# A change to a kernel

A Trainium2 kernel in raw Bass. Each change is traced through the code before it is run; then its result is given, and at the end why.

## The inputs

From the reference program:

~~~python
kernel_name = 'mk_xattn_ffn_d2_seqx_r8_58e187'
~~~

The reference program's inputs, by name, type and shape:

~~~text
x: float32 [32, 64, 256]
ctx_1024: float32 [32, 64, 128]
L0_xattn_Wq: float32 [256, 256]
L0_xattn_bq: float32 [256]
L0_xattn_Wk: float32 [128, 256]
L0_xattn_bk: float32 [256]
L0_xattn_Wv: float32 [128, 256]
L0_xattn_bv: float32 [256]
L0_xattn_Wkv_dca: float32 [128, 512]
L0_xattn_bkv_dca: float32 [512]
L0_xattn_qn_w: float32 [16]
L0_xattn_qn_b: float32 [16]
L0_xattn_kn_w: float32 [16]
L0_xattn_kn_b: float32 [16]
L0_xattn_kn_dca_w: float32 [16]
L0_xattn_kn_dca_b: float32 [16]
L0_xattn_Wo: float32 [256, 256]
L0_xattn_bo: float32 [256]
L0_ffn_gate_w: float32 [256, 768]
L0_ffn_up_w: float32 [256, 768]
L0_ffn_down_w: float32 [768, 256]
L0_ffn_gate_scale: float32 [768]
L0_ffn_up_scale: float32 [768]
L0_ffn_down_scale: float32 [256]
L1_xattn_Wq: float32 [256, 2048]
L1_xattn_Wk: float32 [128, 2048]
L1_xattn_Wv: float32 [128, 2048]
L1_xattn_Wo: float32 [2048, 256]
L1_xattn_gq: float32 [128]
L1_xattn_gk: float32 [128]
L1_ffn_w_gating: float32 [2, 256, 1024]
L1_ffn_w_linear: float32 [1024, 256]
~~~

## The kernel

This version passes the check below. Parts that the changes do not touch are left out, as marked.

~~~python
from contextlib import ExitStack
import numpy as np
import concourse.bass as bass
from concourse import mybir
F32 = mybir.dt.float32
F32R = mybir.dt.float32r
BF16 = mybir.dt.bfloat16
F8 = mybir.dt.float8e4
U32 = mybir.dt.uint32
U16 = mybir.dt.uint16
ALU = mybir.AluOpType
ACT = mybir.ActivationFunctionType
AX = mybir.AxisListType
P = 128
B, S, D, CD = 32, 64, 256, 128
ROWS = B * S
NT = ROWS // P
KD = D // P
PER = P // S
H = 16
# ... lines 21 to 23 left out
MAIN = S - DCA
QK_EPS = 1e-6
SCALE0 = HD0 ** -0.5
PAD = 32
# ... lines 28 to 30 left out
J0 = I0 // P
GT = 4
GR = GT * P
NG = NT // GT
EARLY = {3: (0,), 4: (1,), 5: (2, 3)}
# ... lines 36 to 45 stand in the diff
W1_COLS = KD * H * DH + H * DH
W2_COLS = KD * 2 * I1 + J1 * D
W_CHUNK = 256
W0_CHUNKS = W0_COLS // W_CHUNK
W_PIECE = 1024
W_PIECES = W1_COLS // W_PIECE
NU = NP * NS
# ... lines 53 to 55 left out
def after(eng, sem, count):
    if isinstance(count, int) and count <= 0:
        return
    eng.wait_ge(sem, count)
def run_steps(eng, first, loop_first, loop_last, last, unroll, step):
    for i in range(first, loop_first):
        step(i, i % unroll)
    with eng.Fori(loop_first, loop_last - unroll + 1, unroll) as reg:
        for k in range(unroll):
# ... lines 65 to 81 stand in the diff
    for g in range(first, 1):
        for j in range(steps):
            step(g, j, j % 2)
    with eng.Fori(1, NG - 1, 1) as g:
        for j in range(steps):
# ... lines 87 to 93 left out
def live(i, n):
    return not isinstance(i, int) or 0 <= i < n
def build(nc, A, out):
    x_dram = A["x"].rearrange("b s d -> (b s) d").rearrange("(t p) d -> p t d", p=P)
    out_dram = out.rearrange("b s d -> (b s) d").rearrange("(t p) d -> p t d", p=P)
    ctx_rows = A["ctx_1024"].rearrange("b s d -> (b s) d")
    ctx_dram = ctx_rows.rearrange("(t p) d -> t p d", p=P)
    root = ExitStack()
    with root:
        def sb(stack, name, shape, dt=F32):
# ... lines 104 to 110 stand in the diff
        three_half = sb(root, "three_half", [P, 1])
        row_stats = sb(root, "row_stats", [P, NT, 2])
        row_bn = sb(root, "row_bn", [P, NT, 6])
        row_rstd = sb(root, "row_rstd", [P, NT, 1])
        row_u = sb(root, "row_u", [P, NT])
        row_v = sb(root, "row_v", [P, NT])
        rnd = sb(root, "rnd", [P, 2, W_CHUNK])
        gate_sc = sb(root, "gate_sc", [P, J0])
        up_sc = sb(root, "up_sc", [P, J0])
        down_sc = sb(root, "down_sc", [P, D])
        gq_gk = sb(root, "gq_gk", [P, 2])
        w2 = sb(root, "w2", [P, W2_COLS], BF16)
# ... lines 123 to 128 left out
        w1_hi = sb(root, "w1_hi", [P, W1_COLS], F32R)
        w1_lo = sb(root, "w1_lo", [P, W1_COLS], F32R)
        w1_q = [w[:, 0:KD * H * DH].rearrange("p (k n) -> p k n", k=KD) for w in (w1_hi, w1_lo)]
        w1_k = [w[:, KD * H * DH:W1_COLS] for w in (w1_hi, w1_lo)]
# ... lines 133 to 137 left out
        m_lo = sb(root, "m_lo", [P, H, D], F32R)
        c_xhat = sb(root, "c_xhat", [P, 2, D])
# ... lines 140 to 165 left out
        v_blk = sb(sa, "v_blk", [P, 2, PER, H // 2, 2 * HD0])
        prob = sb(sa, "prob", [P, 2, H, S])
# ... lines 168 to 174 left out
        xT_hi = sb(root, "xT_hi", [P, KD, ROWS], F32R)
        xT_lo = sb(root, "xT_lo", [P, KD, ROWS], F32R)
# ... lines 177 to 188 left out
        m_hi = sb(sm, "m_hi", [P, H, D], F32R)
        sv = ExitStack()
        wv_raw = w1_raw[:, 0:H * DH].rearrange("p (h n) -> p h n", h=H)
        wo_raw = w1_raw[:, H * DH:H * (DH + D)].rearrange("p (h n) -> p h n", h=H)
        wvT = sb(sv, "wvT", [P, 4, CD])
# ... lines 194 to 206 stand in the diff
        sums = sb(sc, "sums", [P, 2, 2 * HC])
        half1 = sb(sc, "half1", [P, 2 * HC])
        rstd1 = sb(sc, "rstd1", [P, 2, 2 * HC])
        tmp1 = sb(sc, "tmp1", [P, 2 * HC])
        pr = sb(sc, "pr", [P, 2, HC, S])
# ... lines 212 to 220 stand in the diff
        sm.close()
        sd = ExitStack()
        xT8 = sb(sd, "xT8", [P, KD, ROWS], F8)
        d_xhat = sb(sd, "d_xhat", [P, 2, D])
        gate_b = sb(sd, "gate_b", [P, 2, GR], BF16)
# ... lines 226 to 263 left out
        gate_done, up_done, down_done = sem("gate_done"), sem("up_done"), sem("down_done")
        silu_ready, hid_ready, hid_hi_ready, hid_lo_ready = sem("silu_ready"), sem("hid_ready"), sem("hid_hi_ready"), sem("hid_lo_ready")
        f_scaled, f_updated = sem("f_scaled"), sem("f_updated")
        piece_in = [sem(f"piece_in{n}") for n in range(W_PIECES)]
        w2_magic, w2_added, w2_ready = sem("w2_magic"), sem("w2_added"), sem("w2_ready")
# ... lines 269 to 274 stand in the diff
        k_done, k_sq_ready, k_sum_ready, k_scaled = sem("k_done"), sem("k_sq_ready"), sem("k_sum_ready"), sem("k_scaled")
# ... lines 276 to 283 stand in the diff
        z_done, z_hi_ready, z_lo_ready, out_done, c_updated = [
            sem(n) for n in ("z_done", "z_hi_ready", "z_lo_ready", "out_done", "c_updated")]
        d_xhat_ready, dT_done, dT_ready = sem("d_xhat_ready"), sem("dT_done"), sem("dT_ready")
        d_gate_done, d_up_done, d_down_done = sem("d_gate_done"), sem("d_up_done"), sem("d_down_done")
        gate_b_ready, gelu_ready, up_b_ready, hid_b_ready, hid8_ready = [
# ... lines 289 to 291 left out
        k_bank = (bank[1], bank[7])
        block = root.enter_context(nc.Block())
# ... lines 294 to 296 left out
        BIAS_DMAS = 4 + PER * (4 + 2 + 4)
        RS_N = 6 + GUESS_N + NEWT_N
        def clip_u(n):
            return min(n, NU) if isinstance(n, int) else n
        def clip(n):
            return min(n, NT) if isinstance(n, int) else n
        def newton_steps(eng, done, base, y, half, tmp, first=0, last=NEWT_N):
            for n in range(first, last, 4):
                if n:
                    eng.wait_ge(done, base + n)
                eng.tensor_tensor(tmp, y, y, ALU.mult).then_inc(done, 1)
                eng.wait_ge(done, base + n + 1)
                eng.tensor_tensor(tmp, tmp, half, ALU.mult).then_inc(done, 1)
                eng.wait_ge(done, base + n + 2)
                eng.tensor_tensor(tmp, three_half[:, :].to_broadcast(tmp.shape), tmp, ALU.subtract).then_inc(done, 1)
                eng.wait_ge(done, base + n + 3)
                eng.tensor_tensor(y, y, tmp, ALU.mult).then_inc(done, 1)
        def first_guess(eng, done, base, half, var_sum, scale, eps, y):
            eng.tensor_scalar(half, var_sum, scale * 0.5, eps * 0.5, ALU.mult, ALU.add).then_inc(done, 1)
            eng.tensor_scalar(y, var_sum, scale, eps, ALU.mult, ALU.add).then_inc(done, 1)
            eng.wait_ge(done, base + 2)
            eng.tensor_scalar(y.bitcast(U32), y.bitcast(U32), 1, None, ALU.logical_shift_right).then_inc(done, 1)
            eng.wait_ge(done, base + 3)
            eng.tensor_scalar(y.bitcast(U32), y.bitcast(U32), -1.0, RSQRT_MAGIC, ALU.mult, ALU.add).then_inc(done, 1)
        def weights_in(eng, g, j):
            u, chunks = J0 * g + j, W_PIECE // W_CHUNK
            if isinstance(g, int):
                if u % chunks == 0:
                    eng.wait_ge(piece_in[u // chunks], 2 * 16)
# ... lines 326 to 358 left out
        def _(sp):
# ... lines 360 to 399 left out
            sp.dma_start(up_sc[:, :], A["L0_ffn_up_scale"].rearrange("(j p) -> p j", p=P),
                         allow_slow_non_contiguous=True).then_inc(sc_in, 16)
            sp.dma_start(down_sc[:, :], A["L0_ffn_down_scale"].partition_broadcast(P)).then_inc(sc_in, 16)
            def step(i, k):
                t = i + 1
                if live(t, NT) and live(t - 2, NT):
                    sp.wait_ge(xT_done, t - 1)
                    sp.dma_start(a_ctx[:, (k + 1) % 2, :], ctx_dram[t]).then_inc(ctx_in[(k + 1) % 2], 16)
            run_steps(sp, A_FIRST, A_LOOP0, A_LOOP1, A_LAST, 2, step)
            sp.wait_ge(x_updated, NT)
# ... lines 410 to 412 left out
            for piece in range(W_PIECES):
                cols = slice(piece * W_PIECE, (piece + 1) * W_PIECE)
                half = slice(piece % 2 * W_PIECE, (piece % 2 + 1) * W_PIECE)
                sp.dma_start(w1_raw[:, cols], wide[piece // 2][:, half]).then_inc(piece_in[piece], 16)
                if piece < 2 * KD:
                    sp.dma_start(w2_raw[:, cols], gu[piece]).then_inc(piece_in[piece], 16)
                else:
                    js = slice((piece - 2 * KD) * J1 // 2, (piece - 2 * KD + 1) * J1 // 2)
                    sp.dma_start(w2_raw[:, cols].rearrange("p (j n) -> p j n", n=D), down[:, js, :]).then_inc(piece_in[piece], 16)
            sp.wait_ge(w1_lo_ready, H * DH // W_CHUNK)
            sp.dma_start(wv_raw, A["L1_xattn_Wv"].rearrange("p (h n) -> p h n", h=H)).then_inc(wvo_in, 16)
            for half in range(2):
                hs = slice(half * H // 2, (half + 1) * H // 2)
                sp.wait_ge(w1_lo_ready, (H * DH + (half + 1) * H // 2 * D) // W_CHUNK)
                sp.dma_start(wo_raw[:, hs, :], A["L1_xattn_Wo"].rearrange("(h p) n -> p h n", p=P)[:, hs, :]).then_inc(wvo_in, 16)
            for n, name in enumerate(("gq", "gk")):
                sp.dma_start(gq_gk[:, n:n + 1], A["L1_xattn_" + name].rearrange("(p n) -> p n", n=1)).then_inc(g_in, 16)
            sp.wait_ge(m_lo_ready, H // 2)
# ... lines 431 to 436 stand in the diff
                sp.wait_ge(cT_done, p - 1)
                sp.wait_ge(ctx_split, p - 1)
                load(p, p % 2)
            for g in range(NG):
                rows = slice(GT * g, GT * (g + 1))
                sp.wait_ge(d_updated, GT * (g + 1))
                sp.dma_start(out_dram[:, rows, :], x_sb[:, rows, :]).then_inc(stored, 16)
            sp.wait_ge(stored, NG * 16)
        @block.gpsimd
        def _(pool):
            pool.memset(ident[:, :], 0.0).then_inc(consts, 1)
            pool.memset(ones_col[:, :], 1.0).then_inc(consts, 1)
            pool.memset(three_half[:, :], 1.5).then_inc(consts, 1)
            pool.wait_ge(consts, 3)
            pool.affine_select(out=ident[:, :], in_=ident[:, :], compare_op=ALU.not_equal, fill=1.0,
# ... lines 452 to 458 left out
            def step(i, k):
                par, nxt = k % 2, (k + 1) % 2
                t = i + 1
                if live(t, NT):
                    pool.wait_ge(xhat_ready, t + 1)
                    pool.tensor_tensor(x_sb[:, t, :], x_sb[:, t, :], bo_bc[:, :], ALU.add).then_inc(x_biased, 1)
                t = i
                if live(t, NT):
                    pool.wait_ge(scaled, t + 1)
                    after(pool, t_done, t - 1)
                    for s in range(2):
                        heads = qk_norm[:, s * H:(s + 1) * H, :]
                        pool.tensor_tensor(heads, heads, ln_w[:, s, :].unsqueeze(1).to_broadcast([P, H, HD0]),
                                           ALU.mult).then_inc(affine, 1)
                    for s in range(2):
                        pool.wait_ge(affine, AFF_N * t + 1 + s)
                        pool.tensor_tensor(
                            qk_pad[:, par, s, :, :, 0:HD0].rearrange("p c g d -> p g c d"),
                            qk_norm[:, s * H:(s + 1) * H, :].rearrange("p (g c) d -> p g c d", g=GRP),
                            ln_b[:, s, :].unsqueeze(1).unsqueeze(1).to_broadcast([P, GRP, NCH, HD0]),
                            ALU.add).then_inc(affine, 1)
                c = i
                if live(c, W0_CHUNKS):
                    pool.wait_ge(magic_steps, 2 * c + 2)
                    cols = bass.ds(c * W_CHUNK, W_CHUNK)
                    magic = rnd[:, par, :]
                    pool.tensor_tensor(w0_raw[:, cols], w0_raw[:, cols], magic, ALU.add).then_inc(w0_steps, 1)
                    pool.wait_ge(w0_steps, 2 * c + 1)
                    pool.tensor_tensor(w0[:, cols], w0_raw[:, cols], magic, ALU.subtract).then_inc(w0_steps, 1)
                t = i - 1
                if live(t, NT):
                    pool.wait_ge(inv_ready, t + 1)
                    for seg, (lo, hi) in enumerate(((0, MAIN), (MAIN, S))):
                        pool.tensor_tensor(prob[:, nxt, :, lo:hi], prob[:, nxt, :, lo:hi],
                                           sinv[:, nxt, seg, :].unsqueeze(2).to_broadcast([P, H, hi - lo]), ALU.mult).then_inc(prob_ready, 1)
# ... lines 494 to 498 left out
            def step(g, j, par):
                u = J0 * g + j
                cols = bass.ds(u * W_CHUNK, W_CHUNK)
                pool.wait_ge(w2_magic, 2 * (u + 1))
                pool.tensor_tensor(w2_raw[:, cols], w2_raw[:, cols], rnd[:, par, :], ALU.add).then_inc(w2_added, 1)
                pool.wait_ge(w2_added, u + 1)
                pool.tensor_tensor(w2[:, cols], w2_raw[:, cols], rnd[:, par, :], ALU.subtract).then_inc(w2_ready, 1)
# ... lines 506 to 513 stand in the diff
                if live(u, NU):
                    pool.wait_ge(p_shifted, u + 1)
                    pool.wait_ge(newton1, NEWT_N * i)
                    pool.tensor_tensor(pr[:, par, :, :], pr[:, par, :, :],
                                       rstd1[:, 1 - par, HC:2 * HC].unsqueeze(2).to_broadcast([P, HC, S]), ALU.mult).then_inc(p_scaled, 1)
# ... lines 519 to 528 stand in the diff
            dve.wait_ge(x_first, 16)
            for t in range(GT):
                dve.bn_stats(row_bn[:, t, :], x_sb[:, t, :]).then_inc(row_steps, 1)
            def centre(base, views, sums):
                n = len(views)
                for view, total in zip(views, sums):
                    dve.tensor_reduce(total, view, AX.X, ALU.add).then_inc(centred, 1)
                dve.wait_ge(centred, base + n)
                dve.tensor_scalar(qk_mean[:, :], qk_mean[:, :], 1.0 / HD0, None, ALU.mult).then_inc(centred, 1)
                if n > 1:
                    dve.tensor_scalar(qk_half[:, :], qk_half[:, :], 1.0 / HD0, None, ALU.mult).then_inc(centred, 1)
                dve.wait_ge(centred, base + n + (2 if n > 1 else 1))
                for view, total in zip(views, sums):
                    dve.tensor_tensor(view, view, total.unsqueeze(2).to_broadcast(view.shape), ALU.subtract).then_inc(centred, 1)
# ... lines 543 to 550 left out
            dve.tensor_tensor(wkv_lo[:, :, 0, :].rearrange("p s (h d) -> p s h d", d=HD0), main,
                              wkv_hi[:, :, 0, :].bitcast(F32).rearrange("p s (h d) -> p s h d", d=HD0), ALU.subtract).then_inc(w_lo_ready, 1)
            dve.tensor_tensor(wkv_lo[:, :, 1, :], wraw[:, 2 * D:4 * D].rearrange("p (s n) -> p s n", s=2),
                              wkv_hi[:, :, 1, :].bitcast(F32), ALU.subtract).then_inc(w_lo_ready, 1)
            dve.tensor_tensor(wq_lo[:, :, :], wraw[:, 4 * D:6 * D].rearrange("p (k n) -> p k n", k=KD),
                              wq_hi[:, :, :].bitcast(F32), ALU.subtract).then_inc(w_lo_ready, 1)
            dve.wait_ge(zeros, 4)
            def normalised(t, k):
                after(dve, xT_done, t - 1)
                dve.tensor_scalar(a_xhat[:, k, :], x_sb[:, t, :], row_stats[:, t, 0:1], row_rstd[:, t, :],
                                  ALU.subtract, ALU.mult).then_inc(xhat_ready, 1)
            normalised(0, 0)
            def step(i, k):
                par, nxt = k % 2, (k + 1) % 2
                t = i - 1
                if live(t, NT):
                    dve.wait_ge(max_ready, 4 * (t + 1))
                    after(dve, pt_done, t - 1)
                    for c in range(2):
                        half = bank[5 + c][:, :].rearrange("p (h s) -> p h s", s=S)
                        hh = slice(c * H // 2, (c + 1) * H // 2)
# ... lines 572 to 582 left out
                if live(t, NT):
# ... lines 584 to 587 left out
                    for seg, (lo, hi) in enumerate(((0, MAIN), (MAIN, S))):
                        for cp in range(2):
                            keys = bank[0][:, D:D + P].rearrange("p (b s) -> p b s", b=PER)[:, :, lo:hi]
# ... lines 591 to 624 left out
                if live(t, NT):
                    dve.wait_ge(v_done, t + 1)
                    after(dve, o_done, t - 1)
                    for b in range(PER):
                        for odd in range(2):
                            half = slice(odd * S, (odd + 1) * S)
# ... lines 631 to 651 left out
                if live(t, NT):
                    dve.wait_ge(s_group, GRP * (t + 1))
                    after(dve, shifted, 4 * t)
                    for c in range(2):
                        half = bank[5 + c][:, :].rearrange("p (h s) -> p h s", s=S)
                        hh = slice(c * H // 2, (c + 1) * H // 2)
# ... lines 658 to 667 left out
            def transposed_lo(t, k):
                dve.wait_ge(fT_hi, t + 1)
                cols = bass.ds(t * P, P)
# ... lines 671 to 675 left out
            def xhat_lo(t, k):
                dve.wait_ge(cxT_hi, t + 1)
                cols = bass.ds(t * P, P)
# ... lines 679 to 684 left out
            def step(g, j, par):
# ... lines 686 to 702 left out
                cols = bass.ds(u * W_CHUNK, W_CHUNK)
                weights_in(dve, g, j)
                dve.wait_ge(w1_hi_ready, u + 1)
                dve.tensor_tensor(w1_lo[:, cols], w1_raw[:, cols], w1_hi[:, cols].bitcast(F32), ALU.subtract).then_inc(w1_lo_ready, 1)
# ... lines 707 to 715 left out
            def group_output(g):
                for b in range(2):
# ... lines 718 to 721 left out
                    rows = x_sb[:, bass.ds(GT * g + 2 * b, 2), :]
                    dve.tensor_tensor(y_tmp[:, :, :], two, down_sc[:, :].unsqueeze(1).to_broadcast([P, 2, D]), ALU.mult).then_inc(f_scaled, 1)
                    dve.wait_ge(f_scaled, 2 * g + b + 1)
                    dve.tensor_tensor(rows, y_tmp[:, :, :], rows, ALU.add).then_inc(f_updated, 2)
# ... lines 726 to 731 left out
            for n in range(H // 2):
                dve.wait_ge(m_hi_ready, n + 1)
                dve.tensor_tensor(m_lo[:, 2 * n:2 * n + 2, :].rearrange("p h n -> p (h n)"), bank[1 + n % 2][:, :],
                                  m_hi[:, 2 * n:2 * n + 2, :].bitcast(F32).rearrange("p h n -> p (h n)"), ALU.subtract).then_inc(m_lo_ready, 1)
            dve.wait_ge(m_lo_ready, H // 2)
            dve.memset(sums[:, :, :], 1.0).then_inc(sums_set, 1)
            dve.wait_ge(sums_set, 1)
            dve.wait_ge(g_in, 2 * 16)
            dve.tensor_tensor(gk_q[:, :], gq_gk[:, 0:1], gq_gk[:, 1:2], ALU.mult).then_inc(g_ready, 1)
            for t in range(NT - GT, NT + 1):
                if t < NT:
                    xhat(t, t % 2, c_xhat)
                if t > NT - GT:
# ... lines 745 to 754 stand in the diff
                if live(u, NU):
                    dve.wait_ge(newton1, NEWT_N * (u + 1))
                    after(dve, kT_done, u - 1)
                    dve.tensor_tensor(k_sc[:, 1 - par, :, :], k_bank[1 - par][:, :].rearrange("p (h n) -> p h n", n=DH),
                                      rstd1[:, 1 - par, 0:HC].unsqueeze(2).to_broadcast([P, HC, DH]), ALU.mult).then_inc(k_scaled, 1)
                if live(i, NU):
                    dve.wait_ge(k_sq_ready, i + 1)
                    dve.tensor_reduce(sums[:, par, 0:HC], k_sq[:, :, :], AX.X, ALU.add).then_inc(k_sum_ready, 1)
                if live(i, NU + 1):
                    dve.wait_ge(k_sum_ready, clip_u(i + 1))
                    after(dve, q_sum_ready, i)
                    after(dve, p_scaled, i - 2)
# ... lines 767 to 807 stand in the diff
                dve.wait_ge(out_done, NS * (p + 1))
                tiles = bass.ds(2 * p, 2)
                dve.tensor_tensor(x_sb[:, tiles, :], bank[6][:, :].rearrange("p (a n) -> p a n", a=2), x_sb[:, tiles, :], ALU.add).then_inc(c_updated, 1)
# ... lines 811 to 817 stand in the diff
                after(dve, dT_done, t - 1)
                dve.tensor_scalar(d_xhat[:, k, :], x_sb[:, t, :], row_stats[:, t, 0:1], row_rstd[:, t, :],
                                  ALU.subtract, ALU.mult).then_inc(d_xhat_ready, 1)
            for t in range(GT):
# ... lines 822 to 831 left out
            def hidden8(u, par):
                dve.wait_ge(gelu_ready, u + 1)
                dve.tensor_tensor(hid_b[:, par, :], gelu_b[:, par, :], up_b[:, par, :], ALU.mult).then_inc(hid_b_ready, 1)
# ... lines 835 to 838 left out
                dve.tensor_scalar(h_magic_b[:, :], h_pow[:, :], E4M3_LEAST, E4M3_IN_BF16, ALU.max, ALU.mult).then_inc(h_steps, 1)
                dve.wait_ge(h_steps, 3 * u + 2)
                dve.tensor_tensor(h_sum[:, :], hid_b[:, par, :], h_magic_b[:, :], ALU.add).then_inc(h_steps, 1)
                dve.wait_ge(h_steps, 3 * u + 3)
                after(dve, d_down_done, u - 1)
                dve.tensor_tensor(hid8[:, par, :], h_sum[:, :], h_magic_b[:, :], ALU.subtract).then_inc(hid8_ready, 1)
            def group_output8(g):
                for b in range(2):
# ... lines 847 to 850 left out
                    rows = x_sb[:, bass.ds(GT * g + 2 * b, 2), :]
                    dve.tensor_copy(y_b[:, :, :], two).then_inc(d_rounded_y, 1)
                    dve.wait_ge(d_rounded_y, 2 * g + b + 1)
                    dve.tensor_tensor(rows, y_b[:, :, :], rows, ALU.add).then_inc(d_updated, 2)
# ... lines 855 to 858 left out
        def _(act):
# ... lines 860 to 865 left out
            def step(i, k):
                par, nxt = k % 2, (k + 1) % 2
                t = i + 1
                if live(t, NT):
# ... lines 870 to 872 left out
                    keys = bank[0][:, D:D + P].rearrange("p (b s) -> p b s", b=PER)
# ... lines 874 to 901 left out
                if live(t, NT):
                    act.wait_ge(pt_done, t + 1)
                    after(act, o_done, t)
                    for s in range(2):
                        act.activation(probT[:, 4 * s:4 * s + 4, :].rearrange("p c n -> p (c n)"), bank[3 + s][:, :], ACT.Copy).then_inc(pt_evac, 1)
            run_steps(act, A_FIRST, A_LOOP0, A_LOOP1, A_LAST, 2, step)
            def transposed_hi(t, k):
                act.wait_ge(fT_done, t + 1)
                act.activation(xT_hi[:, :, bass.ds(t * P, P)], bank[6 + k][:, 0:D].rearrange("p (k n) -> p k n", k=KD), ACT.Copy).then_inc(fT_hi, 1)
            def xhat_hi(t, k):
                act.wait_ge(cxT_done, t + 1)
                act.activation(xT_hi[:, :, bass.ds(t * P, P)], bank[6 + k][:, 0:D].rearrange("p (k n) -> p k n", k=KD), ACT.Copy).then_inc(cxT_hi, 1)
            for t in range(GT):
                transposed_hi(t, t % 2)
            def hidden_hi(u, par):
                act.wait_ge(hid_ready, u + 1)
                after(act, down_done, u - 1)
                act.activation(hid_hi[:, par, :], hid[:, par, :], ACT.Copy).then_inc(hid_hi_ready, 1)
            def step(g, j, par):
# ... lines 921 to 932 left out
                cols = bass.ds(u * W_CHUNK, W_CHUNK)
                act.activation(w1_hi[:, cols], w1_raw[:, cols], ACT.Copy).then_inc(w1_hi_ready, 1)
            run_groups(act, J0, 0, step)
            hidden_hi(NG * J0 - 1, 1)
            for n in range(H // 2):
                if n % 2 == 0:
                    act.wait_ge(wvT_done, n // 2 + 1)
                    after(act, m_done, n)
                    act.activation(wvT[:, :, :].rearrange("p h n -> p (h n)"), bank[0][:, :], ACT.Copy).then_inc(wvT_ready, 1)
                act.wait_ge(m_done, n + 1)
                act.activation(m_hi[:, 2 * n:2 * n + 2, :].rearrange("p h n -> p (h n)"), bank[1 + n % 2][:, :], ACT.Copy).then_inc(m_hi_ready, 1)
            for t in range(NT - GT, NT):
# ... lines 945 to 951 stand in the diff
                par = s % 2
                if live(i, NU):
# ... lines 954 to 959 stand in the diff
                    after(act, s_done, u - 1)
                    act.activation(kT[:, 1 - par, :, :].rearrange("p h n -> p (h n)"), bank[2][:, :], ACT.Copy, scale=gk_q[:, :]).then_inc(kT_ready, 1)
                u = i - 2
# ... lines 963 to 990 stand in the diff
            for t in range(GT):
                transposed_evac(t, t % 2)
            def step(g, j, par):
                u = J1 * g + j
                act.wait_ge(d_gate_done, u + 1)
                after(act, gelu_ready, u - 1)
                act.activation(gate_b[:, par, :], bank[par][:, :], ACT.Copy).then_inc(gate_b_ready, 1)
                act.wait_ge(d_up_done, u + 1)
                after(act, hid_b_ready, u - 1)
                act.activation(up_b[:, par, :], bank[2 + par][:, :], ACT.Copy).then_inc(up_b_ready, 1)
# ... lines 1001 to 1010 left out
        def three(out_, w, v, start, stop, last_of=None):
            (wh, wl), (vh, vl) = w, v
            nc.tensor.matmul(out_, wh, vh, start=start, stop=False)
            nc.tensor.matmul(out_, wh, vl, start=False, stop=False)
            return nc.tensor.matmul(out_, wl, vh, start=False, stop=stop)
        def each_once(cT):
            return cT.rearrange("p b c s -> p (b c s)")[:, S:3 * S]
        @block.tensor
        def _(pe):
# ... lines 1020 to 1022 left out
            def step(i, k):
# ... lines 1024 to 1087 left out
                if live(t, NT):
                    pe.wait_ge(t_evac, 2 * (t + 1))
                    after(pe, shifted, 4 * t)
                    for g in (0, 2, 1, 3):
                        rows = slice(g * PAD, (g + 1) * PAD)
# ... lines 1093 to 1136 left out
            def step(g, j, par):
                u = J0 * g + j
                rows = bass.ds(g * GR, GR)
# ... lines 1140 to 1162 left out
            for n in range(H // 2):
                if n % 2 == 0:
                    after(pe, wvT_ready, n // 2)
                    for hh in range(4):
                        last = nc.tensor.transpose(bank[0][:, hh * P:(hh + 1) * P], wv_raw[:, 2 * n + hh, :], ident[:, :])
                    last.then_inc(wvT_done, 1)
                    pe.wait_ge(wvT_ready, n // 2 + 1)
                after(pe, m_lo_ready, n - 1)
# ... lines 1171 to 1174 left out
            pe.wait_ge(m_lo_ready, H // 2)
            for t in range(NT - GT, NT):
                after(pe, cxT_lo, t - 1)
                xhat_T(t, t % 2, t % 2, c_xhat)
            pe.wait_ge(cxT_lo, NT)
# ... lines 1180 to 1199 stand in the diff
                    pe.wait_ge(pT_lo_ready, u + 1)
# ... lines 1201 to 1271 stand in the diff
                after(pe, dT_ready, t - 1)
                for kk in range(KD):
                    last = nc.tensor.transpose(bank[6 + k][:, kk * P:(kk + 1) * P], d_xhat[:, k, kk * P:(kk + 1) * P], ident[:, :])
                last.then_inc(dT_done, 1)
            for t in range(GT):
                transposed8(t, t % 2)
            def down8(g, j, par):
# ... lines 1279 to 1282 left out
                for r in range(GT):
                    last = nc.tensor.matmul(bank[4 + r // 2][:, (r % 2) * D:(r % 2 + 1) * D],
                                            hid8[:, par, r * P:(r + 1) * P], w2_down[:, j, :],
                                            start=j == 0 and r % 2 == 0, stop=j == J1 - 1, skip_group_check=True)
                last.then_inc(d_down_done, 1)
            def step(g, j, par):
                u = J1 * g + j
                rows = bass.ds(g * GR, GR)
                if j == 0:
                    pe.wait_ge(dT_ready, GT * (g + 1))
                for s, (done, free) in enumerate(((d_gate_done, gate_b_ready), (d_up_done, up_b_ready))):
                    after(pe, free, u - 1)
                    for kk in range(KD):
                        last = nc.tensor.matmul(bank[2 * s + par][:, :], w2_gu[:, kk, s, j * P:(j + 1) * P], xT8[:, kk, rows],
                                                start=kk == 0, stop=kk == KD - 1)
# ... lines 1298 to 1325 left out
~~~

## The check

Each version is built for the chip and then run in the instruction-level simulator with its race detector on. The run must end, and the outputs must be finite and agree with the reference within bounds. A version can fail by a data race, a semaphore race, a deadlock, NaN or inf, wrong values, a read of memory that it has not written, or a refusal by the build. The simulator fills memory that was never written with NaN and refuses most reads of bytes that still belong to an earlier tile.

## Change 1, to the kernel above

~~~diff
--- before.py
+++ after.py
@@ -36,10 +36,10 @@
 DH = 128
 RMS_EPS = 1e-5
 SCALE1 = DH ** -0.5
-HS = 2
-HC = 2 * HS
+HC = 4
+TS = H // HC
 NP = NT // 2
-NS = H // HS
+NS = 2 * TS
 I1 = 1024
 J1 = I1 // P
 W0_COLS = KD * 2 * I0 + J0 * D
@@ -65,17 +65,14 @@
             step(reg + k, (loop_first + k) % unroll)
     for i in range(loop_last, last):
         step(i, i % unroll)
-def run_units(eng, step, pair):
+def run_units(step, pair):
     def one_pair(p, pp):
         for s in range(NS):
             if s == 1:
                 pair(p, pp)
             step(p, NS * p + s, s, pp)
-    one_pair(0, 0)
-    with eng.Fori(1, NP - 2, 2) as p:
-        for n in range(2):
-            one_pair(p + n, 1 - n)
-    one_pair(NP - 1, 1)
+    for p in range(NP):
+        one_pair(p, p % 2)
     for s in range(4):
         step(NP, NU + s, s, 0)
 def run_groups(eng, steps, first, step):
@@ -104,7 +101,9 @@
             return stack.enter_context(nc.sbuf_tensor(name, shape, dt))
         def sem(name):
             return root.enter_context(nc.semaphore(name))
-        bank = [root.enter_context(nc.psum_tensor(f"bank{k}", [P, 512], F32)) for k in range(8)]
+        banks = root.enter_context(nc.psum_tensor("banks", [P, 8 * 512], F32))
+        bank = [banks[:, 512 * k:512 * (k + 1)] for k in range(8)]
+        z_banks = banks[:, 4 * 512:6 * 512].rearrange("p (h n) -> p h n", h=2)[:, :, 0:HC // 2 * P]
         x_sb = sb(root, "x_sb", [P, NT, D])
         ident = sb(root, "ident", [P, P])
         ones_col = sb(root, "ones_col", [P, 1])
@@ -194,13 +193,15 @@
         sv.close()
         sc = ExitStack()
         c_ctx = sb(sc, "c_ctx", [P, 2, 2, CD])
-        c_ctx_hi = sb(sc, "c_ctx_hi", [P, 2, 2, CD], F32R)
-        c_ctx_lo = sb(sc, "c_ctx_lo", [P, 2, 2, CD], F32R)
+        k_ctx = sb(sc, "k_ctx", [P, 2, 2, PER, CD])
+        c_ctx_hi = sb(sc, "c_ctx_hi", [P, 2, 2, PER, CD], F32R)
+        c_ctx_lo = sb(sc, "c_ctx_lo", [P, 2, 2, PER, CD], F32R)
         c_cT_hi = sb(sc, "c_cT_hi", [P, 2, 2, P], F32R)
         c_cT_lo = sb(sc, "c_cT_lo", [P, 2, 2, P], F32R)
         gk_q = sb(sc, "gk_q", [P, 1])
         qT = sb(sc, "qT", [P, 2, HC, P])
-        q_sq = sb(sc, "q_sq", [P, 2, HC, P])
+        q_rows = sb(sc, "q_rows", [P, HC, DH])
+        q_sq = sb(sc, "q_sq", [P, HC, DH])
         k_sq = sb(sc, "k_sq", [P, HC, DH])
         k_sc = sb(sc, "k_sc", [P, 2, HC, DH])
         kT = sb(sc, "kT", [P, 2, HC, P])
@@ -212,9 +213,9 @@
         pmax = sb(sc, "pmax", [P, HC])
         psums = sb(sc, "psums", [P, HC])
         pinv = sb(sc, "pinv", [P, 2, HC])
-        p_blk = sb(sc, "p_blk", [P, 2, HC, P])
-        pT_hi = sb(sc, "pT_hi", [P, HC, P], F32R)
-        pT_lo = sb(sc, "pT_lo", [P, HC, P], F32R)
+        p_n = sb(sc, "p_n", [P, 2, HC, S])
+        pT_hi = sb(sc, "pT_hi", [P, HC // 2, P], F32R)
+        pT_lo = sb(sc, "pT_lo", [P, HC // 2, P], F32R)
         z_hi = sb(sc, "z_hi", [P, HC, P], F32R)
         z_lo = sb(sc, "z_lo", [P, HC, P], F32R)
         sc.close()
@@ -269,6 +270,7 @@
         wvo_in, g_in = sem("wvo_in"), sem("g_in")
         wvT_done, wvT_ready, m_done, m_hi_ready, m_lo_ready = sem("wvT_done"), sem("wvT_ready"), sem("m_done"), sem("m_hi_ready"), sem("m_lo_ready")
         c_ctx_in = [sem("c_ctx_in0"), sem("c_ctx_in1")]
+        k_ctx_in = [sem("k_ctx_in0"), sem("k_ctx_in1")]
         g_ready, sums_set = sem("g_ready"), sem("sums_set")
         c_xhat_ready, cxT_done, cxT_hi, cxT_lo = sem("c_xhat_ready"), sem("cxT_done"), sem("cxT_hi"), sem("cxT_lo")
         cT_done, cT_hi, cT_lo, ctx_split = sem("cT_done"), sem("cT_hi"), sem("cT_lo"), sem("ctx_split")
@@ -276,8 +278,9 @@
         q_done, qT_ready, q_sq_ready, q_sum_ready = sem("q_done"), sem("qT_ready"), sem("q_sq_ready"), sem("q_sum_ready")
         guess1, newton1 = sem("guess1"), sem("newton1")
         s_done = sem("s_done")
-        ctx_hi_ready, blk_zero = sem("ctx_hi_ready"), sem("blk_zero")
-        kT_done, kT_ready, sq_done = sem("kT_done"), sem("kT_ready"), sem("sq_done")
+        ctx_hi_ready = sem("ctx_hi_ready")
+        kT_done, kT_ready = sem("kT_done"), sem("kT_ready")
+        q_copied, qT_done = sem("q_copied"), sem("qT_done")
         pmax_ready, p_shifted, p_scaled, p_exp, psum_ready, pinv_ready, p_ready = [
             sem(n) for n in ("pmax_ready", "p_shifted", "p_scaled", "p_exp", "psum_ready", "pinv_ready", "p_ready")]
         pT_done, pT_hi_ready, pT_lo_ready = sem("pT_done"), sem("pT_hi_ready"), sem("pT_lo_ready")
@@ -431,6 +434,9 @@
             def load(p, pp):
                 rows = ctx_rows[p * 2 * P:(p + 1) * 2 * P, :].rearrange("(a r) d -> r a d", a=2)
                 sp.dma_start(c_ctx[:, pp, :, :], rows).then_inc(c_ctx_in[pp], 16)
+                keys = ctx_rows[p * 2 * P:(p + 1) * 2 * P, :].rearrange("(a b r) d -> r a b d", a=2, b=PER)
+                for half in range(2):
+                    sp.dma_start(k_ctx[half * S:(half + 1) * S, pp, :, :, :], keys).then_inc(k_ctx_in[pp], 16)
             load(0, 0)
             load(1, 1)
             for p in range(2, NP):
@@ -506,8 +512,6 @@
                 pool.wait_ge(hid_hi_ready, u + 1)
                 pool.tensor_tensor(hid_lo[:, par, :], hid[:, par, :], hid_hi[:, par, :].bitcast(F32), ALU.subtract).then_inc(hid_lo_ready, 1)
             run_groups(pool, J0, 0, step)
-            pool.wait_ge(m_lo_ready, H // 2)
-            pool.memset(p_blk[:], 0.0).then_inc(blk_zero, 1)
             def step(p, i, s, pp):
                 par = s % 2
                 u = i - 2
@@ -519,10 +523,16 @@
                 if live(i, NU + 1):
                     pool.wait_ge(guess1, GUESS_N * (i + 1))
                     newton_steps(pool, newton1, NEWT_N * i, rstd1[:, par, :], half1[:, :], tmp1[:, :])
+                u = i - 2
+                if live(u, NU):
+                    pool.wait_ge(pinv_ready, u + 1)
+                    after(pool, pT_done, u - 1)
+                    pool.tensor_tensor(p_n[:, par, :, :], pr[:, par, :, :],
+                                       pinv[:, par, :].unsqueeze(2).to_broadcast([P, HC, S]), ALU.mult).then_inc(p_ready, 1)
             def pair(p, pp):
                 pool.wait_ge(ctx_hi_ready, p + 1)
-                pool.tensor_tensor(c_ctx_lo[:, pp, :, :], c_ctx[:, pp, :, :], c_ctx_hi[:, pp, :, :].bitcast(F32), ALU.subtract).then_inc(ctx_split, 1)
-            run_units(pool, step, pair)
+                pool.tensor_tensor(c_ctx_lo[:, pp, :, :, :], k_ctx[:, pp, :, :, :], c_ctx_hi[:, pp, :, :, :].bitcast(F32), ALU.subtract).then_inc(ctx_split, 1)
+            run_units(step, pair)
         @block.vector
         def _(dve):
             dve.wait_ge(consts, 4)
@@ -745,10 +755,9 @@
                     xhat_lo(t - 1, (t - 1) % 2)
             def ctx_lo(p, pp):
                 dve.wait_ge(cT_hi, p + 1)
-                dve.tensor_tensor(c_cT_lo[:, pp, :, :], bank[2][:, 0:2 * P].rearrange("p (a n) -> p a n", a=2),
+                dve.tensor_tensor(c_cT_lo[:, pp, :, :], bank[1][:, 0:2 * P].rearrange("p (a n) -> p a n", a=2),
                                   c_cT_hi[:, pp, :, :].bitcast(F32), ALU.subtract).then_inc(cT_lo, 1)
             ctx_lo(0, 0)
-            dve.wait_ge(blk_zero, 1)
             def step(p, i, s, pp):
                 par = s % 2
                 u = i - 1
@@ -767,41 +776,34 @@
                     first_guess(dve, guess1, GUESS_N * i, half1[:, :], sums[:, par, :], 1.0 / DH, RMS_EPS, rstd1[:, par, :])
                 if s == 4 and live(i - 5, NU):
                     output(p - 1)
+                u = i - 4
+                if live(u, NU):
+                    dve.wait_ge(z_hi_ready, u + 1)
+                    dve.tensor_tensor(z_lo[:, :, :].rearrange("p (h c) n -> p h (c n)", h=2), z_banks,
+                                      z_hi[:, :, :].bitcast(F32).rearrange("p (h c) n -> p h (c n)", h=2), ALU.subtract).then_inc(z_lo_ready, 1)
                 u = i - 2
                 if live(u, NU):
                     dve.wait_ge(p_exp, u + 1)
                     dve.tensor_reduce(psums[:, :], pr[:, par, :, :], AX.X, ALU.add).then_inc(psum_ready, 1)
-                u = i - 4
-                if live(u, NU):
-                    dve.wait_ge(z_hi_ready, u + 1)
-                    dve.tensor_tensor(z_lo[:, :, :].rearrange("p h n -> p (h n)"), bank[5][:, :],
-                                      z_hi[:, :, :].bitcast(F32).rearrange("p h n -> p (h n)"), ALU.subtract).then_inc(z_lo_ready, 1)
-                u = i - 2
-                if live(u, NU):
                     dve.wait_ge(psum_ready, u + 1)
+                    after(dve, p_ready, 1 * (u - 1))
                     dve.reciprocal(pinv[:, par, :], psums[:, :]).then_inc(pinv_ready, 1)
-                    dve.wait_ge(pinv_ready, u + 1)
-                    after(dve, pT_done, u - 1)
-                    for b in range(PER):
-                        q = slice(b * S, (b + 1) * S)
-                        dve.tensor_tensor(p_blk[q, par, :, q], pr[q, par, :, :],
-                                          pinv[q, par, :].unsqueeze(2).to_broadcast([S, HC, S]), ALU.mult).then_inc(p_ready, 1)
-                u = i - 3
-                if live(u, NU):
-                    dve.wait_ge(pT_hi_ready, u + 1)
-                    dve.tensor_tensor(pT_lo[:, :, :], bank[4][:, :].rearrange("p (c n) -> p c n", n=P),
-                                      pT_hi[:, :, :].bitcast(F32), ALU.subtract).then_inc(pT_lo_ready, 1)
-                if live(i, NU):
-                    dve.wait_ge(sq_done, i + 1)
-                    dve.tensor_copy(sums[:, 1 - par, HC:2 * HC], bank[3][:, HC * S:HC * S + HC]).then_inc(q_sum_ready, 1)
                 u = i - 1
                 s4 = bank[3][:, 0:HC * S].rearrange("p (h s) -> p h s", s=S)
                 if live(u, NU):
                     dve.wait_ge(s_done, u + 1)
                     dve.tensor_reduce(pmax[:, :], s4, AX.X, ALU.max).then_inc(pmax_ready, 1)
                     dve.wait_ge(pmax_ready, u + 1)
-                    after(dve, p_ready, 2 * (u - 1))
+                    after(dve, p_ready, 1 * (u - 1))
                     dve.tensor_tensor(pr[:, 1 - par, :, :], s4, pmax[:, :].unsqueeze(2).to_broadcast([P, HC, S]), ALU.subtract).then_inc(p_shifted, 1)
+                if live(i, NU):
+                    dve.wait_ge(q_sq_ready, i + 1)
+                    dve.tensor_reduce(sums[:, 1 - par, HC:2 * HC], q_sq[:, :, :], AX.X, ALU.add).then_inc(q_sum_ready, 1)
+                u = i - 3
+                if live(u, NU):
+                    dve.wait_ge(pT_hi_ready, u + 1)
+                    dve.tensor_tensor(pT_lo[:, :, :], bank[4][:, 0:HC // 2 * P].rearrange("p (c n) -> p c n", n=P),
+                                      pT_hi[:, :, :].bitcast(F32), ALU.subtract).then_inc(pT_lo_ready, 1)
                 if s == 5 and live(i + 3, NU):
                     ctx_lo(p + 1, 1 - pp)
             def output(p):
@@ -811,7 +813,7 @@
                 dve.wait_ge(c_updated, p + 1)
                 for a in range(2):
                     dve.bn_stats(row_bn[:, 2 * p + a, :], x_sb[:, 2 * p + a, :]).then_inc(row_steps, 1)
-            run_units(dve, step, lambda p, pp: None)
+            run_units(step, lambda p, pp: None)
             row_rstd_of(dve, 8, 3, 0, NT - GT)
             output(NP - 1)
             def transposed8(t, k):
@@ -945,7 +947,7 @@
                 xhat_hi(t, t % 2)
             def ctx_hi(p, pp):
                 act.wait_ge(cT_done, p + 1)
-                act.activation(c_cT_hi[:, pp, :, :].rearrange("p a n -> p (a n)"), bank[2][:, 0:2 * P], ACT.Copy).then_inc(cT_hi, 1)
+                act.activation(c_cT_hi[:, pp, :, :].rearrange("p a n -> p (a n)"), bank[1][:, 0:2 * P], ACT.Copy).then_inc(cT_hi, 1)
             ctx_hi(0, 0)
             act.wait_ge(g_ready, 1)
             def step(p, i, s, pp):
@@ -954,6 +956,11 @@
                     act.wait_ge(k_done, i + 1)
                     after(act, k_sum_ready, i)
                     act.activation(k_sq[:, :, :].rearrange("p h n -> p (h n)"), k_bank[par][:, :], ACT.Square).then_inc(k_sq_ready, 1)
+                u = i - 4
+                if live(u, NU):
+                    act.wait_ge(z_done, u + 1)
+                    after(act, out_done, u)
+                    act.activation(z_hi[:, :, :].rearrange("p (h c) n -> p h (c n)", h=2), z_banks, ACT.Copy).then_inc(z_hi_ready, 1)
                 u = i - 1
                 if live(u, NU):
                     act.wait_ge(kT_done, u + 1)
@@ -963,28 +970,27 @@
                 if live(u, NU):
                     act.wait_ge(p_scaled, u + 1)
                     act.activation(pr[:, par, :, :], pr[:, par, :, :], ACT.Exp, scale=SCALE1).then_inc(p_exp, 1)
-                u = i - 4
-                if live(u, NU):
-                    act.wait_ge(z_done, u + 1)
-                    after(act, out_done, u)
-                    act.activation(z_hi[:, :, :].rearrange("p h n -> p (h n)"), bank[5][:, :], ACT.Copy).then_inc(z_hi_ready, 1)
                 if live(i, NU):
                     act.wait_ge(q_done, i + 1)
-                    after(act, sq_done, i - 1)
-                    act.activation(q_sq[:, par, :, :].rearrange("p h n -> p (h n)"), bank[0][:, :], ACT.Square).then_inc(q_sq_ready, 1)
-                    after(act, s_done, i - 1)
-                    act.activation(qT[:, par, :, :].rearrange("p h n -> p (h n)"), bank[0][:, :], ACT.Copy).then_inc(qT_ready, 1)
+                    after(act, qT_done, i)
+                    act.activation(q_rows[:, :, :].rearrange("p h n -> p (h n)"), bank[0][:, :], ACT.Copy).then_inc(q_copied, 1)
+                    after(act, q_sum_ready, i)
+                    act.activation(q_sq[:, :, :].rearrange("p h n -> p (h n)"), bank[0][:, :], ACT.Square).then_inc(q_sq_ready, 1)
                 if s == 5 and live(i + 3, NU):
                     ctx_hi(p + 1, 1 - pp)
                 u = i - 3
                 if live(u, NU):
                     act.wait_ge(pT_done, u + 1)
                     after(act, z_done, u)
-                    act.activation(pT_hi[:, :, :].rearrange("p c n -> p (c n)"), bank[4][:, :], ACT.Copy).then_inc(pT_hi_ready, 1)
+                    act.activation(pT_hi[:, :, :].rearrange("p c n -> p (c n)"), bank[4][:, 0:HC // 2 * P], ACT.Copy).then_inc(pT_hi_ready, 1)
+                if live(i, NU):
+                    act.wait_ge(qT_done, i + 1)
+                    after(act, s_done, i - 1)
+                    act.activation(qT[:, par, :, :].rearrange("p h n -> p (h n)"), bank[2][:, :], ACT.Copy).then_inc(qT_ready, 1)
             def pair(p, pp):
-                act.wait_ge(c_ctx_in[pp], 8 * (p - pp) + 16)
-                act.activation(c_ctx_hi[:, pp, :, :], c_ctx[:, pp, :, :], ACT.Copy).then_inc(ctx_hi_ready, 1)
-            run_units(act, step, pair)
+                act.wait_ge(k_ctx_in[pp], 16 * (p - pp) + 32)
+                act.activation(c_ctx_hi[:, pp, :, :, :], k_ctx[:, pp, :, :, :], ACT.Copy).then_inc(ctx_hi_ready, 1)
+            run_units(step, pair)
             def transposed_evac(t, k):
                 act.wait_ge(dT_done, t + 1)
                 act.activation(xT8[:, :, bass.ds(t * P, P)], bank[6 + k][:, 0:D].rearrange("p (k n) -> p k n", k=KD), ACT.Copy, saturate=False).then_inc(dT_ready, 1)
@@ -1180,20 +1186,22 @@
             def ctx_T(p, pp):
                 pe.wait_ge(c_ctx_in[pp], 8 * (p - pp) + 16)
                 for a in range(2):
-                    last = nc.tensor.transpose(bank[2][:, a * P:(a + 1) * P], c_ctx[:, pp, a, :], ident[:, :])
+                    last = nc.tensor.transpose(bank[1][:, a * P:(a + 1) * P], c_ctx[:, pp, a, :], ident[:, :])
                 last.then_inc(cT_done, 1)
             ctx_T(0, 0)
             def step(p, i, s, pp):
                 par = s % 2
+                a, g = divmod(s, TS)
+                za, zg = divmod((s - 4) % NS, TS)
                 if live(i, NU):
                     if s == 0:
                         pe.wait_ge(cT_lo, p + 1)
+                    if s == 6:
+                        pe.wait_ge(cT_lo, min(p + 2, NP))
                     after(pe, k_scaled, i - 1)
-                    cols = slice(s * HS * DH, (s + 1) * HS * DH)
-                    for a in range(2):
-                        last = three(k_bank[par][:, a * HS * DH:(a + 1) * HS * DH], (c_cT_hi[:, pp, a, :], c_cT_lo[:, pp, a, :]),
-                                     (w1_k[0][:, cols], w1_k[1][:, cols]), True, True)
-                    last.then_inc(k_done, 1)
+                    cols = slice(g * HC * DH, (g + 1) * HC * DH)
+                    three(k_bank[par][:, :], (c_cT_hi[:, pp, a, :], c_cT_lo[:, pp, a, :]),
+                          (w1_k[0][:, cols], w1_k[1][:, cols]), True, True).then_inc(k_done, 1)
                 u = i - 4
                 if live(u, NU):
                     zp = 1 - pp if s < 4 else pp
@@ -1201,71 +1209,71 @@
                     if s == 4:
                         pe.wait_ge(ctx_split, p + 1)
                     after(pe, z_lo_ready, u)
-                    for a in range(2):
-                        couples = slice(a * HS, (a + 1) * HS)
-                        last = three(bank[5][:, a * HS * P:(a + 1) * HS * P].rearrange("p (c n) -> p c n", n=P),
-                                     (c_ctx_hi[:, zp, a, :], c_ctx_lo[:, zp, a, :]), (pT_hi[:, couples, :], pT_lo[:, couples, :]), True, True)
+                    for b in range(PER):
+                        q = slice(b * S, (b + 1) * S)
+                        for m, (c, v) in enumerate(((c_ctx_hi, pT_hi), (c_ctx_hi, pT_lo), (c_ctx_lo, pT_hi))):
+                            for half in range(2):
+                                rows = slice(half * S, (half + 1) * S)
+                                last = nc.tensor.matmul(bank[4 + half][:, 0:HC // 2 * P].rearrange("p (c n) -> p c n", n=P)[:, :, q],
+                                                        c[rows, zp, za, b, :], v[rows, :, q], start=m == 0, stop=m == 2)
                     last.then_inc(z_done, 1)
                 u = i - 1
                 if live(u, NU):
                     pe.wait_ge(k_scaled, u + 1)
-                    after(pe, kT_ready, u)
-                    if s == 6:
-                        pe.wait_ge(cT_lo, min(p + 2, NP) if isinstance(p, int) else p + 2)
+                    pe.wait_ge(qT_ready, u + 1)
                     for n in range(HC):
                         last = nc.tensor.transpose(bank[2][:, n * P:(n + 1) * P], k_sc[:, 1 - par, n, :], ident[:, :])
                     last.then_inc(kT_done, 1)
                 if live(i, NU):
-                    after(pe, qT_ready, i)
-                    rows = bass.ds(p * 2 * P, 2 * P)
-                    for hh in range(HS):
-                        h = HS * s + hh
-                        for kk in range(KD):
-                            last = three(bank[0][:, hh * 2 * P:(hh + 1) * 2 * P], tuple(w[:, kk, h * DH:(h + 1) * DH] for w in w1_q),
-                                         (xT_hi[:, kk, rows], xT_lo[:, kk, rows]), kk == 0, kk == KD - 1)
+                    after(pe, q_sq_ready, i)
+                    rows = bass.ds((2 * p + a) * P, P)
+                    cols = slice(g * HC * DH, (g + 1) * HC * DH)
+                    for kk in range(KD):
+                        last = three(bank[0][:, :], (xT_hi[:, kk, rows], xT_lo[:, kk, rows]),
+                                     (w1_q[0][:, kk, cols], w1_q[1][:, kk, cols]), kk == 0, kk == KD - 1)
                     last.then_inc(q_done, 1)
                 if s == 5 and live(i + 3, NU):
-                    pe.wait_ge(kT_ready, i)
+                    pe.wait_ge(k_scaled, i)
                     ctx_T(p + 1, 1 - pp)
                 u = i - 1
                 if live(u, NU):
                     pe.wait_ge(kT_ready, u + 1)
                     pe.wait_ge(qT_ready, u + 1)
                     after(pe, p_shifted, u)
-                    pe.wait_ge(q_sum_ready, i)
                     for n in range(HC):
                         for b in range(PER):
                             q = slice(b * S, (b + 1) * S)
-                            last = nc.tensor.matmul(bank[3][q, n * S:(n + 1) * S], qT[:, 1 - par, n % HS * 2 + n // HS, q],
+                            last = nc.tensor.matmul(bank[3][q, n * S:(n + 1) * S], qT[:, 1 - par, n, q],
                                                     kT[:, 1 - par, n, q], start=True, stop=True)
                     last.then_inc(s_done, 1)
                 u = i - 3
                 if live(u, NU):
-                    pe.wait_ge(p_ready, 2 * (u + 1))
+                    pe.wait_ge(p_ready, 1 * (u + 1))
                     after(pe, pT_lo_ready, u)
-                    for n in range(HC):
-                        last = nc.tensor.transpose(bank[4][:, n * P:(n + 1) * P], p_blk[:, 1 - par, n, :], ident[:, :])
+                    after(pe, z_lo_ready, u)
+                    for c in range(HC // 2):
+                        last = nc.tensor.transpose(bank[4][:, c * P:(c + 1) * P],
+                                                   p_n[:, 1 - par, 2 * c:2 * c + 2, :].rearrange("p h s -> p (h s)"), ident[:, :])
                     last.then_inc(pT_done, 1)
                 if live(i, NU):
-                    pe.wait_ge(q_sq_ready, i + 1)
-                    after(pe, p_shifted, i - 1)
+                    pe.wait_ge(q_copied, i + 1)
+                    after(pe, kT_ready, i)
                     for n in range(HC):
-                        last = nc.tensor.matmul(bank[3][:, HC * S + n:HC * S + n + 1], q_sq[:, par, n % HS * 2 + n // HS, :], ones_col[:, :], start=True, stop=True)
-                    last.then_inc(sq_done, 1)
+                        last = nc.tensor.transpose(bank[2][:, n * P:(n + 1) * P], q_rows[:, n, :], ident[:, :])
+                    last.then_inc(qT_done, 1)
                 u = i - 4
                 if live(u, NU):
-                    z_step = (s - 4) % NS
                     pe.wait_ge(z_lo_ready, u + 1)
-                    if z_step == 0:
+                    if s == 4:
                         after(pe, c_updated, p)
                     for n in range(HC):
-                        h = HS * z_step + n % HS
+                        h = HC * zg + n
                         for m, (z, w) in enumerate(((z_hi, m_hi), (z_hi, m_lo), (z_lo, m_hi))):
-                            last = nc.tensor.matmul(bank[6][:, n // HS * D:(n // HS + 1) * D], z[:, n, :], w[:, h, :],
-                                                    start=z_step == 0 and n == 0 and m == 0,
-                                                    stop=z_step == NS - 1 and n % HS == HS - 1 and m == 2, skip_group_check=True)
+                            last = nc.tensor.matmul(bank[6][:, za * D:(za + 1) * D], z[:, n % 2 * 2 + n // 2, :], w[:, h, :],
+                                                    start=s == 4 and n == 0 and m == 0,
+                                                    stop=zg == TS - 1 and n == HC - 1 and m == 2, skip_group_check=True)
                     last.then_inc(out_done, 1)
-            run_units(pe, step, lambda p, pp: None)
+            run_units(step, lambda p, pp: None)
             pe.wait_ge(w2_ready, NG * J0)
             def transposed8(t, k):
                 pe.wait_ge(d_xhat_ready, t + 1)
~~~

### Trace

1. Hunks in order.
 - Constants: HC=4, TS=4, NS=8, with NP=8 and NU=64. A unit is now one tile `a` and four heads of group `g`.
 - `run_units`: plain loops.
 - PSUM: one `banks` tensor; `z_banks` is columns 0:256 of banks 4 and 5.
 - SBUF: new `k_ctx`, `q_rows`, `p_n`; wider `c_ctx_hi/lo`; smaller `q_sq`, `pT_hi/lo`; `p_blk` gone.
 - Semaphores: new `k_ctx_in`, `q_copied`, `qT_done`; `blk_zero` and `sq_done` gone.
 - SP: key loads to both partition halves.
 - Pool: memset removed, `p_n` added, split over `k_ctx`.
 - DVE: order changed, q sums by reduce, context read from bank 1.
 - ACT: order changed, `q_rows` and `q_sq` from bank 0, `qT` from bank 2.
 - PE: context transposes in bank 1, new k, q, z, pT, qT and out shapes.

2. Loop. The old loop covered p=0, then 1..6, then 7, with pp=p%2; `one_pair(p, p % 2)` gives the same. The tail is i=64..67 with pp=0. The last z is u=63 at i=67, s=3: `(s - 4) % NS`=7, so za=1, zg=3, and zp=1-0=1, the slot of pair 7. Correct.

3. SBUF growth: k_ctx +4096, c_ctx_hi/lo +4096, q_rows +2048, q_sq -2048, p_blk to p_n -2048, pT -2048. The net is +4096 bytes per partition. Other allocations are left out, so no total can be formed.

4. Key loads. `"(a b r) d -> r a b d"` over 256 rows gives r=64, matching 64 partitions. Each load adds 32 to `k_ctx_in[pp]`. For p=0 the wait is 32; for p=2 it is 64; for p=7 (pp=1) it is 128, four loads on that slot. Can a later load fill an earlier count? `load(p)` waits `ctx_split >= p-1`, so the pool has finished the split of pair p-2, which followed ACT's wait and read. Closed. `c_ctx` reuse is held by `cT_done`.

5. Context slots. ACT's pair p runs before s=1 and overwrites slot pp, read by z of pair p-2. At pair p, s=0, ACT has already waited z_done for u=8p-4, beyond the last unit 8p-9 of pair p-2. Closed. z at s=4 waits `ctx_split >= p+1`, so lo and hi are both written.

6. Bank 1 is `k_bank[0]` and now also takes the context transposes. At s=5, k goes to bank 7; the last bank 1 unit is i-1. `pe.wait_ge(k_scaled, i)` covers DVE's read, and ACT's square before it through sums, guess and Newton. k at s=6 waits `cT_lo >= min(p+2, 8)`; ctx_lo ran after ctx_hi. For p=7 no ctx_T runs and cT_lo is already 8. Closed. The first ctx_T(0) follows `m_lo_ready >= 8`, which clears the m products from banks 1 and 2.

7. q path. `bank[0]` becomes [128 rows, 512], with xT stationary and the weights moving. The next q waits q_sq_ready i; the copy is also covered, since PE's qT of unit i-1 waited `q_copied >= i`. `q_rows` is rewritten after `qT_done >= i`. `q_sq` is rewritten after `q_sum_ready >= i`. The reduce gives [P,4] sums per query row, the layout rstd1 needs, written to sums[1-par] and read by first_guess at i+1; p_scaled for u=i-2 uses rstd1[1-par] after newton1 N*i. Correct indices.

8. Bank 2 holds qT of unit i, then kT of unit i at step i+1. kT(i-1) waits `qT_ready >= i`; qT(i) waits `kT_ready >= i`. ACT is its only reader. SBUF qT[par] is rewritten after `s_done >= i-1`, which covers unit i-2. Closed. In scores, qT index n and kT index n are now the same head; output partitions are queries. Correct.

9. Bank 4 is shared by pT and z. z(i-4) waits pT_lo_ready i-3, which follows the ACT and DVE reads. pT(i-3) waits z_lo_ready i-3, so z units through i-4 have been read. The next z also waits z_lo. Every crossing has a wait.

10. z. Row halves use K=64 at partitions 0 and 64 and write banks 4 and 5 separately. The Trainium skill's PSUM page warns that different row tiles must not write one bank at once; they do not here. Does b=1's start damage b=0? The same page says start clears bits, not data, over the bank; b=0 has issued m=2 by then, and matmuls land in order. Closed. Operands: `c[rows, zp, za, b, :]` [64,128] and `v[rows, :, q]` [64,2,64] share partitions; output [128,2,64].

11. Head mapping. pT partition half*64+key, couple c, is head 2c+half. z_hi slot is half*2+c. Out uses `n % 2 * 2 + n // 2`: n=1 gives 2 (half 1, c 0), n=2 gives 1, n=3 gives 3. Weight index HC*zg+n. Correct. Bank 6 starts once, at s=4 n=0, after c_updated; za=1 columns find clear bits and overwrite.

12. Softmax. p_n[par] is rewritten after `pT_done >= u-1`, covering u-2. pr is overwritten for unit i-1 after p_ready i-2, covering i-3. pinv[par] waits the same way. The removed `pinv_ready` wait guarded the in-engine use of psums: does the next reduce race with reciprocal? The next reduce waits p_exp(u+1), which follows p_scaled(u+1) on pool, issued after p_n(u) waited pinv_ready. Closed.

13. Removed `p_blk` memset and the blk_zero wait. No printed reader of p_blk remains, and p_n is fully written on all 128 partitions. The pool's m_lo_ready wait also went: its first sc access is newton after guess1, issued by DVE after m_lo_ready; its first c_ctx_lo write follows ACT's wait on loads that SP issued after `sp.wait_ge(m_lo_ready, H // 2)`. Which earlier bytes sc overlays is left out.

14. Deadlock, step i.
 - PE order: k(i), z(i-4), kT(i-1), q(i), ctx_T, s(i-1), pT(i-3), qT(i), out(i-4).
 - ACT: k_sq, z_hi, kT, exp, q copies, ctx_hi, pT_hi, qT. This agrees with PE; exp(i-2) needs p_shifted from DVE's step i-1.
 - DVE: k work, output, z_lo, psum, pmax, q sum, pT_lo, ctx_lo. psum needs exp(i-2), which needs PE only through kT(i-1); q sum needs q(i).
 - Pool: p_scaled(i-2), newton(i), p_n(i-2); pinv comes from the same DVE step after guess(i). No cycle.
 - First trip i=0: only k, q, qT and newton are live; the waits on zero are skipped. At i=64, first_guess uses clip_u, 64, reached.

15. Legality. The DVE subtracts take one PSUM input each; `z_banks` spans two banks in one read, ACT and DVE in turn. Pool touches SBUF only. Each matmul stays in one bank of 512 columns.

16. Nothing traced fails. The riskiest new access is pT and z sharing bank 4, closed by `after(pe, z_lo_ready, u)` before the pT transposes and the pT_lo_ready wait before z. What remains open is the unprinted space total and the overlay. The forecast is a pass.

Verdict before the run: it passes the check (chance of passing: 77 in 100).

### Result

The version passed the check. It also gave the right result on a Trainium2 chip.

## Why change 1 passed

A near version failed with a data race:

~~~text
PsumBankConflict: PSUM bank conflict (core 0): PE WRITE(bank5) and the earlier PE WRITE(bank5) both use PSUM bank 5, partitions 0-31, and nothing orders them: the earlier instruction is PE instruction #2101 and engine PE is only synchronized with PE instructions through #2088. PSUM collision: two Tensor Engine matmuls from different row tiles (stationary operands at SBUF partitions 0 and 64, tiling mode 64x128) write the same PSUM bank quadrant (partitions 0-127 and 0-127) without ordering. The PE array runs different row tiles of one tiling mode concurrently; on trn2 this is NRT error 1004 (PSUM_COLLISION) at 4 or more fp32 columns per matmul and silently wrong sums at 1-2 columns.
[cut]
~~~

From that version to this one:

~~~diff
--- before.py
+++ after.py
@@ -102,5 +102,7 @@
         def sem(name):
             return root.enter_context(nc.semaphore(name))
-        bank = [root.enter_context(nc.psum_tensor(f"bank{k}", [P, 512], F32)) for k in range(8)]
+        banks = root.enter_context(nc.psum_tensor("banks", [P, 8 * 512], F32))
+        bank = [banks[:, 512 * k:512 * (k + 1)] for k in range(8)]
+        z_banks = banks[:, 4 * 512:6 * 512].rearrange("p (h n) -> p h n", h=2)[:, :, 0:HC // 2 * P]
         x_sb = sb(root, "x_sb", [P, NT, D])
         ident = sb(root, "ident", [P, P])
@@ -778,6 +780,6 @@
                 if live(u, NU):
                     dve.wait_ge(z_hi_ready, u + 1)
-                    dve.tensor_tensor(z_lo[:, :, :].rearrange("p h n -> p (h n)"), bank[5][:, :],
-                                      z_hi[:, :, :].bitcast(F32).rearrange("p h n -> p (h n)"), ALU.subtract).then_inc(z_lo_ready, 1)
+                    dve.tensor_tensor(z_lo[:, :, :].rearrange("p (h c) n -> p h (c n)", h=2), z_banks,
+                                      z_hi[:, :, :].bitcast(F32).rearrange("p (h c) n -> p h (c n)", h=2), ALU.subtract).then_inc(z_lo_ready, 1)
                 u = i - 2
                 if live(u, NU):
@@ -959,5 +961,5 @@
                     act.wait_ge(z_done, u + 1)
                     after(act, out_done, u)
-                    act.activation(z_hi[:, :, :].rearrange("p h n -> p (h n)"), bank[5][:, :], ACT.Copy).then_inc(z_hi_ready, 1)
+                    act.activation(z_hi[:, :, :].rearrange("p (h c) n -> p h (c n)", h=2), z_banks, ACT.Copy).then_inc(z_hi_ready, 1)
                 u = i - 1
                 if live(u, NU):
@@ -1208,10 +1210,11 @@
                         pe.wait_ge(ctx_split, p + 1)
                     after(pe, z_lo_ready, u)
-                    for half in range(2):
-                        rows = slice(half * S, (half + 1) * S)
-                        for b in range(PER):
-                            q = slice(b * S, (b + 1) * S)
-                            last = three(bank[5][:, :].rearrange("p (c h n) -> p c h n", h=2, n=P)[:, :, half, q],
-                                         (c_ctx_hi[rows, zp, za, b, :], c_ctx_lo[rows, zp, za, b, :]), (pT_hi[rows, :, q], pT_lo[rows, :, q]), True, True)
+                    for b in range(PER):
+                        q = slice(b * S, (b + 1) * S)
+                        for m, (c, v) in enumerate(((c_ctx_hi, pT_hi), (c_ctx_hi, pT_lo), (c_ctx_lo, pT_hi))):
+                            for half in range(2):
+                                rows = slice(half * S, (half + 1) * S)
+                                last = nc.tensor.matmul(bank[4 + half][:, 0:HC // 2 * P].rearrange("p (c n) -> p c n", n=P)[:, :, q],
+                                                        c[rows, zp, za, b, :], v[rows, :, q], start=m == 0, stop=m == 2)
                     last.then_inc(z_done, 1)
                 u = i - 1
@@ -1248,4 +1251,5 @@
                     pe.wait_ge(p_ready, 1 * (u + 1))
                     after(pe, pT_lo_ready, u)
+                    after(pe, z_lo_ready, u)
                     for c in range(HC // 2):
                         last = nc.tensor.transpose(bank[4][:, c * P:(c + 1) * P],
@@ -1266,5 +1270,5 @@
                         h = HC * zg + n
                         for m, (z, w) in enumerate(((z_hi, m_hi), (z_hi, m_lo), (z_lo, m_hi))):
-                            last = nc.tensor.matmul(bank[6][:, za * D:(za + 1) * D], z[:, n, :], w[:, h, :],
+                            last = nc.tensor.matmul(bank[6][:, za * D:(za + 1) * D], z[:, n % 2 * 2 + n // 2, :], w[:, h, :],
                                                     start=s == 4 and n == 0 and m == 0,
                                                     stop=zg == TS - 1 and n == HC - 1 and m == 2, skip_group_check=True)
~~~

The easiest place to break was the z product. It now contracts 64 keys at a time, with stationary operands `c[rows, zp, za, b, :]` starting at partition 0 or 64, so its matmuls are different row tiles. The PSUM page says different row tiles must not write one bank at the same time, and that software must keep them apart.

The passing version sends each half to its own bank: `bank[4 + half][:, 0:HC // 2 * P]`. Both `b` passes of one half share that half's row tile.

The near version wrote both halves through `bank[5][:, :].rearrange("p (c h n) -> p c h n", h=2, n=P)[:, :, half, q]`. Its message names two PE writes to bank 5 from stationary operands at partitions 0 and 64 in tiling mode 64x128, with nothing ordering them. Disjoint columns did not help.

Because bank 4 also holds the pT transposes, the split needs order both ways. `after(pe, z_lo_ready, u)` before those transposes waits until DVE has read the earlier z. The z of unit i-4 comes after ACT's `pT_hi_ready` and DVE's `pT_lo_ready` reads of the same unit. `z_banks` and the index `n % 2 * 2 + n // 2` follow the new layout.

The trace in hindsight. The forecast was right. Step 10 decided it: it tested the row halves against the row-tile rule and found separate banks; step 9 closed the sharing of bank 4. Step 12 is incomplete on one point: the removed `pinv_ready` wait stood before DVE's `p_blk` multiply and ordered its read of `pinv`, not only a use of `psums`. That multiply is now Pool's, behind `pool.wait_ge(pinv_ready, u + 1)`, and the step's conclusion about the next reduce holds. The space total (step 3) and the overlay of earlier bytes (step 13) rested on left-out lines; the pass settles both for the build and simulator.

To carry over. When a matmul's contraction is split into halves starting at partitions 0 and 64, check that the two row tiles do not write the same PSUM bank quadrant or are ordered by a wait or an explicit drain; then check the waits in both directions for any bank that the split newly shares.
